# A change to a kernel

A Trainium2 kernel in raw Bass. Each change is traced through the code before it is run; then its result is given, and at the end why.

## The inputs

From the reference program:

~~~python
kernel_name = 'mk_prb_d1_jaxref_r8_dc11f1'
_drawn_inputs = setup_inputs
def setup_inputs(seed: int=0):
    np.random.seed(seed)
    _w = jnp.asarray
    def _L0_attn_setup():
        import jax, jax.numpy as jnp
        import numpy as np
        D_MODEL = 128
        SCALE = float(np.sqrt(D_MODEL))
        key = jax.random.key(seed)
        k1, k2, k3 = jax.random.split(key, 3)
        input_data = jax.random.normal(k1, (4, 256, D_MODEL), dtype=jnp.float32)
        qk = jax.random.normal(k2, (D_MODEL, D_MODEL), dtype=jnp.float32) / SCALE
        ov = jax.random.normal(k3, (D_MODEL, D_MODEL), dtype=jnp.float32) / SCALE
        return {'input_data': input_data, 'qk': qk, 'ov': ov}
    _L0_attn_in = _L0_attn_setup()
    def _L0_ffn_setup():
        import jax, jax.numpy as jnp
        import numpy as np
        B, S, D, F, E = (8, 128, 128, 512, 8)
        EPS = 1e-05
        key = jax.random.key(seed)
        ks = jax.random.split(key, 4)
        s = 0.02
        return {'input_features': jax.random.normal(ks[0], (B, S, D), jnp.float32), 'centroids': jax.random.normal(ks[1], (E, D), jnp.float32) * 0.1, 'ln_g': jnp.ones((E, D), jnp.float32), 'ln_b': jnp.zeros((E, D), jnp.float32), 'w1': jax.random.normal(ks[2], (E, D, F), jnp.float32) * s, 'b1': jnp.zeros((E, F), jnp.float32), 'w2': jax.random.normal(ks[3], (E, F, D), jnp.float32) * s, 'b2': jnp.zeros((E, D), jnp.float32)}
    _L0_ffn_in = _L0_ffn_setup()
    _d = {'L0_attn_input_data': _L0_attn_in['input_data'], 'L0_attn_qk': _L0_attn_in['qk'], 'L0_attn_ov': _L0_attn_in['ov'], 'L0_ffn_centroids': _L0_ffn_in['centroids'], 'L0_ffn_ln_g': _L0_ffn_in['ln_g'], 'L0_ffn_ln_b': _L0_ffn_in['ln_b'], 'L0_ffn_w1': _L0_ffn_in['w1'], 'L0_ffn_b1': _L0_ffn_in['b1'], 'L0_ffn_w2': _L0_ffn_in['w2'], 'L0_ffn_b2': _L0_ffn_in['b2']}
    _x0 = _d['L0_attn_input_data']
    _d['L0_attn_input_data'] = jax.random.normal(jax.random.fold_in(jax.random.key(seed), 1), (2, 2048, 128), dtype=_x0.dtype)
    del _x0
    return _d
def setup_inputs(seed=0):
    import zlib
    import numpy as np
    out = dict(_drawn_inputs(seed))
    spreads = {'L0_ffn_ln_g': (1.0, 0.6),
     'L0_ffn_ln_b': (0.0, 2.0),
     'L0_ffn_b1': (0.0, 0.635),
     'L0_ffn_b2': (0.0, 0.1)}
    factors = {}
    for name, (base, spread) in spreads.items():
        noise = np.random.default_rng([zlib.crc32(name.encode()), seed]).standard_normal(out[name].shape)
        drawn = base * np.exp(spread * noise) if base else spread * noise
        out[name] = jnp.asarray(drawn.astype(out[name].dtype))
    for name, factor in factors.items():
        out[name] = (out[name] * factor).astype(out[name].dtype)
    return out
~~~

## The kernel

This version passes the check below. Parts that the changes do not touch are left out, as marked.

~~~python
import concourse.bass as bass
from concourse import mybir
from contextlib import ExitStack
F32 = mybir.dt.float32
F16 = mybir.dt.float16
BF16 = mybir.dt.bfloat16
I32 = mybir.dt.int32
U32 = mybir.dt.uint32
ALU = mybir.AluOpType
ACT = mybir.ActivationFunctionType
AX = mybir.AxisListType
P = 128
EPS = 1e-5
W_SCALE = 16.0
QK_SCALE = 64.0
SHIFT = 32.0
MASK = -1e30
LAST = P - 1
def flat(ap):
    return ap.rearrange("p a b -> p (a b)")
def build(nc, x, qk, ov, cent, ln_g, ln_b, w1, b1, w2, b2, sorted_x, sorted_y, out):
    B, S, D = x.shape
    E, _, F = w1.shape
    assert D == P
    N = B * S
    NT = N // P
    GT = 4
    GW = GT * P
    NG = N // GW
    NQ = 4
    BG = S // GW
    BT = S // P
    FC = F // P
    FT = 2
    FW = FT * P
    NS = NT // FT + E
    UNITS = [GT * (g + 1) for g in range(BG)]
    STEPS = sum(UNITS)
    SCALE = float(D) ** -0.5
    x_t = x.rearrange("b (t p) d -> p (b t) d", p=P)
    out_t = out.rearrange("b (t p) d -> p (b t) d", p=P)
    with ExitStack() as ctx:
        def sb(name, shape, dt=F32):
            return ctx.enter_context(nc.sbuf_tensor(name, shape, dt))
        def sem(name):
            return ctx.enter_context(nc.semaphore(name))
        x_sb = sb("x_sb", [P, NT, P])
# ... lines 48 to 83 left out
        CT = sb("CT", [P, P])
# ... lines 85 to 114 left out
        zero = sb("zero", [P, 2 * P], F16)
        row_max = sb("row_max", [P, GT, BG])
        row_m = sb("row_m", [P, GT])
        neg_max = sb("neg_max", [P, GT, P], F16)
        p_sb = sb("p_sb", [P, 2, GW])
        p_hi = sb("p_hi", [P, 2, GW], F16)
        p_lo = sb("p_lo", [P, 2, GW], F16)
        oT = sb("oT", [P, GW])
        inv_den = sb("inv_den", [P, 2, 2])
        xs_sb = sb("xs_sb", [P, 2, FT, 2 * P], F16)
# ... lines 125 to 129 left out
        psum = ctx.enter_context(nc.psum_tensor("psum", [P, 8, 512], F32))
# ... lines 131 to 140 left out
        s_dve = sem("s_dve")
# ... lines 142 to 193 left out
        s_sum = sem("s_sum")
# ... lines 195 to 210 left out
        def tile(t, i, n=P):
            return flat(t[:, bass.ds(i, 1), :])
        def most(t, g):
            return t[:, bass.ds(g * GT, GT), 0:LAST]
        xn_g, hi_g, lo_g, x_g = (t[:].rearrange("p (g t) d -> p g (t d)", t=GT) for t in (xn, xa_hi, xa_lo, x_sb))
        w1_flat, w2_flat = (flat(t[:]) for t in (w1_hl, w2_hl))
        hidden_ps = [psum[:, 2 * u:2 * u + 2, :].rearrange("p a b -> p (a b)") for u in range(2)]
        def cols(t, i, n=GW):
            return t[:, bass.ds(i * n, n)]
        def wait(eng, s, n):
            if not isinstance(n, int) or n > 0:
                eng.wait_ge(s, n)
        LAGS = 4
        class Tick:
            def __init__(self, reg, n):
                self.reg, self.n = reg, n
            def __add__(self, k):
                return Tick(self.reg, self.n + k)
            def __sub__(self, k):
                return Tick(self.reg, self.n - k)
        def of(t):
            return t.n if isinstance(t.reg, int) else t.reg + t.n
        def par(t):
            return t.n % 2
        def is_in(t):
            return not isinstance(t.reg, int) or 0 <= t.n < NG
        def ticks(eng, tick):
            for n in range(LAGS):
                tick(Tick(0, n))
            with eng.Fori(LAGS // 2, NG // 2) as r:
                for u in range(2):
                    tick(Tick(r * 2, u))
            for n in range(NG, NG + LAGS + 1):
                tick(Tick(0, n))
        DIAG_UNITS = ((0, 1), (2, 3, 4), (5, 6, 7), ())
        wide = [P, NT, E]
        def linked(eng, s):
            steps = [0]
            def link(ins):
                steps[0] += 1
                ins.then_inc(s, 1)
                eng.wait_ge(s, steps[0])
            return link
        def choose_experts(eng):
            link = linked(eng, s_choose)
            eng.wait_ge(s_affp, NG)
            link(eng.tensor_copy(flat(aff[:]), bank[7][:, 0:NT * E]))
            eng.tensor_reduce(amax[:], aff[:], AX.X, ALU.max).then_inc(s_amax, 1)
            eng.wait_ge(s_amax, 1)
            link(eng.tensor_tensor(hit[:], aff[:], amax[:, :].unsqueeze(2).broadcast_to(wide), ALU.is_equal))
            link(eng.tensor_tensor(hit[:], hit[:], rank_w[:, :].unsqueeze(1).broadcast_to(wide), ALU.mult))
            link(eng.tensor_reduce(posf[:], hit[:], AX.X, ALU.max))
            link(eng.tensor_tensor(onehot[:], hit[:], posf[:, :].unsqueeze(2).broadcast_to(wide), ALU.is_equal))
            eng.tensor_copy(onehot16[:], onehot[:]).then_inc(s_onehot, 1)
        def block_experts(eng):
            eng.wait_ge(s_base, 1)
            link = linked(eng, s_blocks)
            link(eng.tensor_tensor(slot_hit[:], slot[:], base[0:1, :].unsqueeze(1).broadcast_to([1, NS, E]), ALU.is_ge))
            link(eng.tensor_reduce(tile_ef[:], slot_hit[:], AX.X, ALU.add))
            eng.tensor_scalar(tile_e[:, 0:NS], tile_ef[:], -1.0, None, ALU.add).then_inc(s_tile_e, 1)
# ... lines 271 to 301 left out
        def _(sp):
# ... lines 303 to 318 left out
            def block_of(t, k):
                return (t[bass.ds(k, 1), :, :, :]).rearrange("k p t d -> p (k t) d")
            def load_sorted(k, u):
                sp.dma_start(xs_sb[:, u, :, :], block_of(src, k)).then_inc(s_xs[u], 16)
            def store_sorted(k, u):
                sp.wait_ge(s_ysb, k + 1)
                sp.dma_start(block_of(dst, k), y_sb[:, u, :].rearrange("p (t d) -> p t d", d=P)).then_inc(s_yst[u], 16)
            def move(k, u):
                if not isinstance(k, int) or k < NS:
                    wait(sp, s_tr, k - 1)
                    load_sorted(k, u)
                if not isinstance(k, int) or k >= 4:
                    store_sorted(k - 4, u)
            for k in range(4):
                move(k, k % 2)
            with sp.Fori(2, NS // 2) as r:
                for u in range(2):
                    move(r * 2 + u, u)
# ... lines 337 to 346 left out
        def _(pool):
# ... lines 348 to 357 left out
            pool.iota(rank_w[:], pattern=[[-1, E]], base=E, channel_multiplier=0,
                      allow_small_or_imprecise_dtypes=True).then_inc(s_const, 1)
            pool.iota(slot[:], pattern=[[1, NS], [0, E]], base=0, channel_multiplier=0,
                      allow_small_or_imprecise_dtypes=True).then_inc(s_const, 1)
            n = 12
            pool.wait_ge(s_const, n)
# ... lines 364 to 389 left out
                               pattern=[[-1, P]], channel_multiplier=0).then_inc(s_const, 1)
            def tick(t):
                if is_in(t):
                    pool.wait_ge(s_xa, of(t) + 1)
                    u = par(t)
                    if is_in(t - 2):
                        wait(pool, s_x2lo, of(t) - 1)
                    r2 = rs[:, 1, bass.ds(of(t) * GT, GT)].unsqueeze(2).broadcast_to([P, GT, P])
                    pool.tensor_tensor(out=x2_f[:, u, :, :],
                                       in0=xn[:, bass.ds(of(t) * GT, GT), :], in1=r2, op=ALU.mult).then_inc(s_x2f, 1)
                if is_in(t - 1):
                    g = of(t - 1)
                    pool.wait_ge(s_xahi, g + 1)
                    pool.tensor_tensor(out=most(xa_lo, g), in0=most(xn, g), in1=most(xa_hi, g),
                                       op=ALU.subtract).then_inc(s_xalo, 1)
                    pool.wait_ge(s_x2hi, g + 1)
                    to = x2[:, bass.ds(g * GT, GT), :]
                    pool.tensor_tensor(out=to[:, :, P:2 * P - 1], in0=x2_f[:, 1 - par(t), :, 0:LAST],
                                       in1=to[:, :, 0:LAST], op=ALU.subtract).then_inc(s_x2lo, 1)
            ticks(pool, tick)
            def base(b):
                with pool.Fori(b * BG, (b + 1) * BG) as g:
                    pool.tensor_tensor(out=tile(x_g, g, GW), in0=tile(x_g, g, GW), in1=tile(xn_g, g, GW),
                                       op=ALU.add).then_inc(s_basep, 1)
            base(0)
            place_tokens(pool)
            pool.wait_ge(s_x2lo, NG)
            pool.wait_ge(s_zeroed, 16)
            for i in range(NT):
                pool.indirect_dma_start(out=sorted_x[:, :], out_offset=bass.IndirectOffsetOnAxis(
                    ap=pos[:, i:i + 1], axis=0), in_=x2[:, i, :], in_offset=None).then_inc(s_scat, 16)
            base(1)
            pool.wait_ge(s_basep, NG)
            for u in range(2):
                pool.wait_ge(s_yst[u], 16 * NS // 2)
            for i in range(NT):
                pool.indirect_dma_start(out=yg[:, i, :], out_offset=None, in_=sorted_y[:, :],
                                        in_offset=bass.IndirectOffsetOnAxis(
                                            ap=pos[:, i:i + 1], axis=0)).then_inc(s_gath, 16)
            pool.wait_ge(s_gath, 16 * NT)
            yg_g = yg[:].rearrange("p (g t) d -> p g (t d)", t=GT)
            with pool.Fori(0, NG - 1) as g:
                y = yg[:, bass.ds(g * GT, GT), :]
                pool.tensor_tensor(out=y, in0=y, in1=alpha[:, bass.ds(g * GT, GT)].unsqueeze(2).broadcast_to([P, GT, P]),
                                   op=ALU.mult).then_inc(s_yal, 1)
                pool.wait_ge(s_yal, g + 1)
                pool.wait_ge(s_att, g * 2 + 2)
                pool.tensor_tensor(out=tile(x_g, g, GW), in0=tile(x_g, g, GW), in1=tile(yg_g, g, GW),
                                   op=ALU.add).then_inc(s_sum, 1)
        N_CONST = 23
        N_SMALL = 9
        H = NT // NQ
        @block.vector
        def _(v):
            chain = [0]
            def link(ins):
                chain[0] += 1
                ins.then_inc(s_dve, 1)
                v.wait_ge(s_dve, chain[0])
            def statistics(h):
                v.wait_ge(s_xin[h], 16 * NG // NQ)
                for t in range(h * H, (h + 1) * H):
                    v.bn_stats(stats[:, t, :], x_sb[:, t, :]).then_inc(s_bn, 1)
                v.wait_ge(s_bn, (h + 1) * H)
                for t in range(h * H, (h + 1) * H):
                    v.bn_aggr(mv[:, t, :], stats[:, t, :]).then_inc(s_ag, 1)
                v.wait_ge(s_ag, (h + 1) * H)
            def variances(h):
                a = slice(h * H, (h + 1) * H)
                var = mv[:, a, 1:2].rearrange("p a b -> p (a b)")
                link(v.tensor_scalar(vs[:, 0, 0, a], var, EPS, None, ALU.add))
                link(v.reciprocal(nw[:, 0, 0, a], vs[:, 0, 0, a]))
                link(v.tensor_tensor(nw[:, 0, 1, a], nw[:, 0, 0, a], var, ALU.mult))
                v.tensor_scalar(vs[:, 0, 1, a], nw[:, 0, 1, a], EPS, None, ALU.add).then_inc(s_dve_roots, 1)
            def inverse_roots(h):
                a = slice(h * H, (h + 1) * H)
                v.wait_ge(s_actc, h + 1)
                v.wait_ge(s_dve_roots, h + 1)
                link(v.reciprocal(rs[:, :, a], vs[:, 1, :, a]))
                link(v.tensor_tensor(nw[:, 0, :, a], rs[:, :, a], rs[:, :, a], ALU.mult))
                link(v.tensor_tensor(nw[:, 1, :, a], nw[:, 0, :, a], vs[:, 0, :, a], ALU.mult))
                link(v.tensor_scalar(nw[:, 0, :, a], nw[:, 1, :, a], -0.5, 1.5, ALU.mult, ALU.add))
                link(v.tensor_tensor(rs[:, :, a], rs[:, :, a], nw[:, 0, :, a], ALU.mult))
            statistics(0)
            variances(0)
            v.wait_ge(s_const, N_CONST)
            v.wait_ge(s_small, 1)
            v.tensor_copy(smallT[:], bank[0][:, 0:24]).then_inc(s_smallc, 1)
            v.tensor_copy(U_sb[:], bank[1][:, 0:P]).then_inc(s_smallc, 1)
            v.tensor_copy(ovC[:, 0:P], bank[2][:, 0:P]).then_inc(s_smallc, 1)
            v.tensor_copy(ovC[:, P:P + 1], ident[:, LAST:P]).then_inc(s_smallc, 1)
            inverse_roots(0)
            def folded():
                v.wait_ge(s_small, 2)
                v.tensor_scalar(G_hi[:], bank[3][:, 0:P], QK_SCALE, None, ALU.mult).then_inc(s_halves, 1)
                v.tensor_scalar(cent_hi[:], bank[4][:, 0:E], QK_SCALE, None, ALU.mult).then_inc(s_halves, 1)
                v.wait_ge(s_halves, 2)
                v.scalar_tensor_tensor(out=G_lo[:], in0=bank[3][:, 0:P], scalar=QK_SCALE, in1=G_hi[:],
                                       op0=ALU.mult, op1=ALU.subtract).then_inc(s_smallc, 1)
                v.scalar_tensor_tensor(out=cent_lo[:], in0=bank[4][:, 0:E], scalar=QK_SCALE, in1=cent_hi[:],
                                       op0=ALU.mult, op1=ALU.subtract).then_inc(s_smallc, 1)
            def b1_halves():
                v.wait_ge(s_b1hi, 1)
                link(v.scalar_tensor_tensor(out=b1_hl[:], in0=b1_sb[:], scalar=W_SCALE, in1=b1_hi[:],
                                            op0=ALU.mult, op1=ALU.subtract))
                v.tensor_copy(b1_hl[0:E, :], b1_hi[0:E, :]).then_inc(s_b1, 1)
            def tick(t):
                if is_in(t):
                    g, grp = of(t), [P, GT, P]
                    on = bass.ds(g * GT, GT)
                    to = xn[:, on, :]
                    v.tensor_tensor(to, x_sb[:, on, :], mv[:, on, 0:1].broadcast_to(grp), ALU.subtract).then_inc(s_centred, 1)
                    v.wait_ge(s_centred, g + 1)
                    v.tensor_tensor(to, to, rs[:, 0, on].unsqueeze(2).broadcast_to(grp), ALU.mult).then_inc(s_xa, 1)
                if is_in(t - 1):
                    g = of(t - 1)
                    v.wait_ge(s_w2hi, g + 1)
                    v.scalar_tensor_tensor(out=tile(w2_hl, g)[:, F:2 * F], in0=w2_raw[:, par(t - 1), :], scalar=W_SCALE,
                                           in1=tile(w2_hl, g)[:, 0:F], op0=ALU.mult, op1=ALU.subtract).then_inc(s_w2lo, 1)
                if is_in(t - 2):
                    g = of(t - 2)
                    v.wait_ge(s_w1hi, g + 1)
                    v.scalar_tensor_tensor(out=tile(w1_hl, g)[:, F:2 * F], in0=bank[5 + par(t)][:], scalar=W_SCALE,
                                           in1=tile(w1_hl, g)[:, 0:F], op0=ALU.mult, op1=ALU.subtract).then_inc(s_w1lo, 1)
                if is_in(t):
                    g = of(t)
                    A = A_e[:, par(t), :]
                    v.tensor_scalar(A, CT[:], smallT[:, bass.ds(g + E, 1)], None, ALU.mult).then_inc(s_Aw, 1)
                    v.wait_ge(s_Aw, g + 1)
                    v.tensor_copy(A[:, LAST:P], smallT[:, bass.ds(g + 2 * E, 1)]).then_inc(s_Ae, 1)
                if is_in(t - 4):
                    g = of(t - 4)
                    v.wait_ge(s_qhi, g + 1)
                    v.scalar_tensor_tensor(out=cols(qT_lo, g), in0=bank[2 + par(t)][:], scalar=1.0 / QK_SCALE,
                                           in1=cols(qT_hi, g), op0=ALU.mult, op1=ALU.subtract).then_inc(s_qlo, 1)
                if isinstance(t.reg, int) and t.n == 0:
                    folded()
                    b1_halves()
                if isinstance(t.reg, int) and t.n < NQ:
                    if t.n:
                        inverse_roots(t.n)
                    if t.n + 1 < NQ:
                        statistics(t.n + 1)
                        variances(t.n + 1)
            ticks(v, tick)
            v.wait_ge(s_b2hi, 1)
            link(v.scalar_tensor_tensor(out=b2_lo[:], in0=b2_sb[:], scalar=W_SCALE, in1=b2_hi[:],
                                        op0=ALU.mult, op1=ALU.subtract))
            link(v.tensor_copy(b2_hl[:], b2_lo[:]))
            v.tensor_copy(b2_hl[0:1, :], b2_hi[0:1, :]).then_inc(s_b2, 1)
            def reduce_unit(n, par, i, c, width, wait_extra=None):
                v.wait_ge(s_max_mm, n + 1)
                v.tensor_reduce(row_max[:, i, c:c + 1] if isinstance(c, int) else row_max[:, i, bass.ds(c, 1)],
                                bank[2 + par][:, 0:width], AX.X, ALU.max).then_inc(s_max, 1)
            def row_maxima(b, g, units_done):
                v.wait_ge(s_max, units_done)
                if g:
                    link(v.tensor_reduce(row_m[:], row_max[:, :, 0:g + 1], AX.X, ALU.max))
                    m = row_m[:]
                else:
                    m = row_max[:, :, 0]
                v.tensor_scalar(neg_max[:, :, LAST], m, -1.0, SHIFT, ALU.mult, ALU.add).then_inc(s_neg, 1)
            def shift(b, g):
                v.wait_ge(s_negT, b * BG + g + 1)
                q = qT_hi[96:P, (b * BG + g) * GW:(b * BG + g + 1) * GW]
                v.tensor_tensor(q, q, bank[5][96:P, :], ALU.add).then_inc(s_shift, 1)
            def weights_low(n, par, off):
                v.wait_ge(s_exp, n + 1)
                wait(v, s_pvlo, n - 1)
                v.tensor_tensor(p_lo[:, par, off:GW], p_sb[:, par, off:GW], p_hi[:, par, off:GW],
                                ALU.subtract).then_inc(s_plo, 1)
            def quotients(b, g):
                for f in range(2):
                    n = (b * BG + g) * 2 + f
                    v.wait_ge(s_basep, b * BG + g + 1)
                    v.wait_ge(s_fin, n + 1)
                    o = bank[6 + f][:, 0:2 * (P + 1)].rearrange("p (t d) -> p t d", t=2)
                    wait(v, s_att, n - 1)
                    link(v.reciprocal(inv_den[:, f, :], o[:, :, P]))
                    for t in range(2):
                        dst = x_sb[:, (b * BG + g) * GT + f * 2 + t, :]
                        ins = v.scalar_tensor_tensor(out=dst, in0=o[:, t, 0:P], scalar=inv_den[:, f, t:t + 1], in1=dst,
                                                     op0=ALU.mult, op1=ALU.add)
                    ins.then_inc(s_att, 1)
            def first_maxima(b):
                n0 = b * STEPS
                for i in range(GT):
                    reduce_unit(n0 + i, i % 2, i, 0, (i + 1) * P)
                row_maxima(b, 0, n0 + GT)
                if b == 0:
                    choose_experts(v)
                shift(b, 0)
            def attention(b):
                n0 = b * STEPS
                u0 = n0 + GT
                for g in range(BG):
                    more = g + 1 < BG
                    def unit(k):
                        i, c = k % GT, g + k // GT
                        reduce_unit(u0 + g * GT + k, i % 2, i, c, GW if c == g else (i + 1) * P)
                    if g:
                        with v.Fori(0, g) as c:
                            for i in range(GT):
                                if more:
                                    reduce_unit(c * GT + (u0 + i), i % 2, i, c, GW)
                                weights_low(c * GT + (n0 + i), i % 2, 0)
                    for i in range(GT):
                        units = DIAG_UNITS[i] if more else ()
                        for k in units[:1]:
                            unit(k)
                        if more and i == GT - 1:
                            u0 += GT * (g + 2)
                            row_maxima(b, g + 1, u0)
                        weights_low(n0 + g * GT + i, i % 2, i * P)
                        for k in units[1:]:
                            unit(k)
                    if more:
                        shift(b, g + 1)
                    n0 += GT * (g + 1)
                    quotients(b, g)
            def ffn():
                def lows(k, u):
                    v.wait_ge(s_hhi, k + 1)
                    v.scalar_tensor_tensor(out=h_lo[:, u, :], in0=hidden_ps[u], scalar=0.0, in1=h_hi[:, u, :],
                                           op0=ALU.max, op1=ALU.subtract).then_inc(s_hlo, 1)
                def turned(k, u):
                    v.wait_ge(s_tr, k + 1)
                    v.tensor_copy(x2T[:, u, :], bank[6 + u][:].bitcast(F16)[:, 0:2 * FW]).then_inc(s_x2T, 1)
                turned(0, 0)
                turned(1, 1)
                lows(0, 0)
                turned(2, 0)
                lows(1, 1)
                turned(3, 1)
                with v.Fori(1, NS // 2 - 1) as r:
                    for u in range(2):
                        lows(r * 2 + u, u)
                        turned(r * 2 + (u + 2), u)
                for u in range(2):
                    lows(NS - 2 + u, u)
            def last_group():
                v.wait_ge(s_gath, 16 * NT)
                v.wait_ge(s_att, 2 * NG)
                for i in range((NG - 1) * GT, NT):
                    ins = v.scalar_tensor_tensor(out=x_sb[:, i, :], in0=yg[:, i, :], scalar=alpha[:, i:i + 1],
                                                 in1=x_sb[:, i, :], op0=ALU.mult, op1=ALU.add)
                ins.then_inc(s_sum_last, 1)
            first_maxima(0)
            attention(0)
            block_experts(v)
            v.wait_ge(s_actc, NQ + 1)
            link(v.tensor_scalar(eneg[:], eneg[:], 1.0, None, ALU.add))
            link(v.reciprocal(alpha[:], eneg[:]))
            ffn()
            first_maxima(1)
            attention(1)
            last_group()
        @block.scalar
        def _(a):
            for dst, src in ((small[0:8, :], cent), (small[8:16, :], ln_g), (small[16:24, :], ln_b),
                             (qk_sb[:], qk), (ov_sb[:], ov),
                             (b1_sb[0:E, :], b1), (b1_sb[E:2 * E, :], b1),
                             (b2_sb[0:1, :], b2.rearrange("(o e) f -> o (e f)", o=1)),
                             (b2_sb[1:2, :], b2.rearrange("(o e) f -> o (e f)", o=1))):
                a.dma_start(dst, src).then_inc(s_win, 16)
            def roots(h):
                t = slice(h * H, (h + 1) * H)
                a.wait_ge(s_dve_roots, h + 1)
                a.activation(vs[:, 1, :, t], vs[:, 0, :, t], ACT.Sqrt).then_inc(s_actc, 1)
            roots(0)
            a.wait_ge(s_win, 16 * N_SMALL)
            a.activation(b1_hi[:], b1_sb[:], ACT.Copy, scale=W_SCALE).then_inc(s_b1hi, 1)
            def tick(t):
                if is_in(t):
                    g = of(t)
                    a.wait_ge(s_xa, g + 1)
                    a.activation(most(xa_hi, g), most(xn, g), ACT.Copy).then_inc(s_xahi, 1)
                    u = par(t)
                    a.wait_ge(s_wl[1][u], (g - u) * 8 + 16)
                    a.activation(tile(w2_hl, g)[:, 0:F], w2_raw[:, u, :], ACT.Copy, scale=W_SCALE).then_inc(s_w2hi, 1)
                if isinstance(t.reg, int) and t.n + 1 < NQ:
                    roots(t.n + 1)
                if is_in(t - 2):
                    g = of(t - 2)
                    a.wait_ge(s_kp, g + 1)
                    for half, to, s in ((0, kT_hi, s_khi), (1, kT_lo, s_klo)):
                        a.activation(cols(to, g), bank[par(t)][:].bitcast(F16)[:, half * GW:(half + 1) * GW],
                                     ACT.Copy).then_inc(s, 1)
                if is_in(t - 1):
                    g = of(t - 1)
                    a.wait_ge(s_w1p, g + 1)
                    a.activation(tile(w1_hl, g)[:, 0:F], bank[5 + par(t - 1)][:], ACT.Copy, scale=W_SCALE).then_inc(s_w1hi, 1)
                    a.wait_ge(s_x2f, g + 1)
                    a.activation(x2[:, bass.ds(g * GT, GT), 0:LAST], x2_f[:, par(t - 1), :, 0:LAST], ACT.Copy).then_inc(s_x2hi, 1)
                if is_in(t - 3):
                    g = of(t - 3)
                    a.wait_ge(s_qp, g + 1)
                    a.activation(cols(qT_hi, g), bank[2 + par(t - 3)][:], ACT.Copy, scale=1.0 / QK_SCALE).then_inc(s_qhi, 1)
            ticks(a, tick)
            a.activation(b2_hi[:], b2_sb[:], ACT.Copy, scale=W_SCALE).then_inc(s_b2hi, 1)
            def counts():
                a.wait_ge(s_cnt, 1)
                a.activation(flat(cum[:, 0, :, :]), bank[5][:, NT * E:2 * NT * E], ACT.Copy).then_inc(s_cntc, 1)
                a.activation(flat(below[:]), bank[5][:, 0:NT * E], ACT.Copy).then_inc(s_cntc, 1)
            def exp_step(n, par, off):
                a.wait_ge(s_sc, n + 1)
                wait(a, s_pv, n - 1)
                wait(a, s_plo, n - 1)
                a.activation(p_hi[:, par, off:GW], bank[par][:, off:GW], ACT.Exp, scale=SCALE).then_inc(s_phi, 1)
                a.activation(p_sb[:, par, off:GW], bank[par][:, off:GW], ACT.Exp, scale=SCALE).then_inc(s_exp, 1)
            def attention(b):
                n0 = b * STEPS
                for g in range(BG):
                    if g:
                        with a.Fori(0, g) as c:
                            for i in range(GT):
                                exp_step(c * GT + (n0 + i), i % 2, 0)
                    if b == 0 and g == 1:
                        counts()
                    for i in range(GT):
                        exp_step(n0 + g * GT + i, i % 2, i * P)
                    n0 += GT * (g + 1)
                    a.wait_ge(s_pvlo, n0)
                    if b * BG + g:
                        a.wait_ge(s_fin, 2 * (b * BG + g))
                    a.activation(oT[:], bank[4][:], ACT.Copy).then_inc(s_oT, 1)
            def ffn():
                def highs(k, u):
                    a.wait_ge(s_z, k + 1)
                    a.activation(h_hi[:, u, :], hidden_ps[u], ACT.Relu).then_inc(s_hhi, 1)
                def rows(k, u):
                    a.wait_ge(s_y, k + 1)
                    if not isinstance(k, int) or k >= 2:
                        a.wait_ge(s_yst[u], (k - u) * 8)
                    a.activation(y_sb[:, u, :], bank[4 + u][:, 0:FT * P], ACT.Copy,
                                 scale=1.0 / (W_SCALE * W_SCALE)).then_inc(s_ysb, 1)
                highs(0, 0)
                for k in range(2):
                    highs(k + 1, (k + 1) % 2)
                    rows(k, k % 2)
                with a.Fori(1, NS // 2 - 1) as r:
                    for u in range(2):
                        highs(r * 2 + (u + 1), 1 - u)
                        rows(r * 2 + u, u)
                highs(NS - 1, 1)
                rows(NS - 2, 0)
                rows(NS - 1, 1)
            attention(0)
            a.wait_ge(s_amax, 1)
            a.activation(eneg[:], amax[:], ACT.Exp, scale=-1.0 / QK_SCALE).then_inc(s_actc, 1)
            ffn()
            attention(1)
        @block.tensor
        def _(pe):
            pe.wait_ge(s_const, N_CONST)
            pe.wait_ge(s_win, 16 * N_SMALL)
            mm = pe.matmul
            pe.transpose(bank[0][:, 0:24], small[:], ident[0:24, 0:24])
            mm(bank[1][:, 0:P], qk_sb[:], CT[:], start=True, stop=True)
            mm(bank[2][:, 0:P], CT[:], ov_sb[:], start=True, stop=True).then_inc(s_small, 1)
            pe.wait_ge(s_smallc, 4)
            mm(bank[4][:, 0:E], CT[:], smallT[:, 0:E], start=True, stop=True)
            mm(bank[3][:, 0:P], U_sb[:], CT[:], start=True, stop=True).then_inc(s_small, 1)
            pe.wait_ge(s_smallc, 6)
            def tick(t):
                if is_in(t - 3):
                    g = of(t - 3)
                    pe.wait_ge(s_klo, g + 1)
                    if is_in(t - 5):
                        pe.wait_ge(s_qlo, g - 1)
                    q = bank[2 + par(t - 3)][:]
                    mm(q, G_hi[:], cols(kT_hi, g), start=True, stop=False)
                    mm(q, G_hi[:], cols(kT_lo, g), start=False, stop=False)
                    mm(q, G_lo[:], cols(kT_hi, g), start=False, stop=True).then_inc(s_qp, 1)
                    for i in range(GT):
                        hi, lo = (k[:, bass.ds(g * GW + i * P, P)] for k in (kT_hi, kT_lo))
                        to = bank[7][:, bass.ds(g * (GT * E) + i * E, E)]
                        mm(to, hi, cent_hi[:], start=True, stop=False)
                        mm(to, hi, cent_lo[:], start=False, stop=False)
                        m = mm(to, lo, cent_hi[:], start=False, stop=True)
                    m.then_inc(s_affp, 1)
                if is_in(t - 2):
                    g = of(t - 2)
                    pe.wait_ge(s_xalo, g + 1)
                    for half, x16 in enumerate((xa_hi, xa_lo)):
                        for i in range(GT):
                            c = half * GW + i * P
                            m = pe.transpose(bank[par(t)][:].bitcast(F16)[:, c:c + P], tile(x16, g * GT + i), ident16[:])
                    m.then_inc(s_kp, 1)
                if is_in(t):
                    g, u = of(t), par(t)
                    pe.wait_ge(s_Ae, g + 1)
                    pe.wait_ge(s_b1, 1)
                    pe.wait_ge(s_wl[0][u], (g - u) * 8 + 16)
                    if is_in(t - 2):
                        pe.wait_ge(s_w1lo, g - 1)
                    mm(bank[5 + u][:], A_e[:, u, :], w1_raw[:, u, :], start=True, stop=False)
                    mm(bank[5 + u][:], tile(pick_b1, g), b1_hl[:], start=False, stop=True).then_inc(s_w1p, 1)
            ticks(pe, tick)
            pe.wait_ge(s_w1lo, E)
            pe.wait_ge(s_qlo, NG)
            def counts():
                pe.wait_ge(s_onehot, 1)
                oh = flat(onehot16[:])
                mm(bank[5][:, 0:NT * E], upper[:], oh, start=True, stop=True)
                mm(bank[5][:, NT * E:2 * NT * E], ones16[:], oh, start=True, stop=True).then_inc(s_cnt, 1)
            def max_unit(n, b, g, par, i, c, width):
                wait(pe, s_max, n - 1)
                q = (b * BG + g) * GW + i * P
                diag = width is not None
                w = width or GW
                dst = bank[2 + par][:, 0:w]
                first = mm(dst, qT_hi[:, q:q + P], kT_hi[:, bass.ds(c * GW + b * S, w)], start=True, stop=not diag)
                if diag:
                    mm(bank[2 + par][:, w - P:w], ident16[:], mask_qk[:], start=False, stop=True).then_inc(s_max_mm, 1)
                else:
                    pe_last[0].then_inc(s_max_mm, 1)
            pe_last = [None]
            def mmk(*args, **kw):
                pe_last[0] = pe.matmul(*args, **kw)
                return pe_last[0]
            mm = mmk
            def shift(b, g):
                nth = b * BG + g
                if nth == 2:
                    pe.wait_ge(s_cntc, 2)
                pe.wait_ge(s_neg, nth + 1)
                for i in range(GT):
                    t = mm(bank[5][:, i * P:(i + 1) * P], neg_max[:, i, :], ident16[:], start=True, stop=True)
                t.then_inc(s_negT, 1)
            def scores(n, b, g, par, j, off):
                wait(pe, s_exp, n - 1)
                q = slice((b * BG + g) * GW + off, (b * BG + g + 1) * GW)
                k = bass.ds(j * P + b * S, P) if not isinstance(j, int) else slice(b * S + j * P, b * S + (j + 1) * P)
                dst = bank[par][:, off:GW]
                mm(dst, kT_hi[:, k], qT_hi[:, q], start=True, stop=False)
                mm(dst, kT_hi[:, k], qT_lo[:, q], start=False, stop=False)
                diag = isinstance(j, int) and j >= g * GT
                mm(dst, kT_lo[:, k], qT_hi[:, q], start=False, stop=not diag)
                if diag:
                    mm(bank[par][:, off:off + P], ident16[:], mask_kq[:], start=False, stop=True)
                pe_last[0].then_inc(s_sc, 1)
            def rows(t, b, j):
                return tile(t, j + b * BT)
            def weighted(n, b, g, par, j, off):
                first = isinstance(j, int) and j == 0
                if first:
                    wait(pe, s_oT, b * BG + g)
                pe.wait_ge(s_phi, n + 1)
                to, w = bank[4][:, off:GW], p_hi[:, par, off:GW]
                mm(to, rows(xa_hi, b, j), w, start=first, stop=False, skip_group_check=True)
                mm(to, rows(xa_lo, b, j), w, start=False, stop=False, skip_group_check=True).then_inc(s_pv, 1)
            def weighted_low(n, b, g, par, j, off):
                pe.wait_ge(s_plo, n + 1)
                last = isinstance(j, int) and j == g * GT + GT - 1
                mm(bank[4][:, off:GW], rows(xa_hi, b, j), p_lo[:, par, off:GW], start=False, stop=last,
                   skip_group_check=True).then_inc(s_pvlo, 1)
            def project(b, g):
                nth = b * BG + g
                if nth == 0:
                    pe.wait_ge(s_choose, 1)
# ... lines 851 to 853 left out
                for f in range(2):
                    for t in range(2):
                        i = f * 2 + t
                        m = mm(bank[6 + f][:, t * (P + 1):(t + 1) * (P + 1)], oT[:, i * P:(i + 1) * P], ovC[:],
                               start=True, stop=True)
                    m.then_inc(s_fin, 1)
            def first_maxima(b):
                for i in range(GT):
                    max_unit(b * STEPS + i, b, 0, i % 2, i, 0, (i + 1) * P)
                shift(b, 0)
            def attention(b):
                n0 = b * STEPS
                u0 = n0 + GT
                for g in range(BG):
                    more = g + 1 < BG
                    def unit(k):
                        i, c = k % GT, g + k // GT
                        max_unit(u0 + g * GT + k, b, g + 1, i % 2, i, c, None if c == g else (i + 1) * P)
                    def step(c, i, first=False):
                        j = c * GT + i
                        on = isinstance(c, int) and c == g
                        units = DIAG_UNITS[i] if more and on else ()
                        if not (on and i == GT - 1):
                            scores(j + (n0 + 1), b, g, (i + 1) % 2, j + 1, (i + 1) * P if on else 0)
                        if more and not on:
                            max_unit(j + u0, b, g + 1, i % 2, i, c, None)
                        for k in units[:1]:
                            unit(k)
                        if first and g:
                            project(b, g - 1)
                        if not first:
                            weighted_low(j + (n0 - 1), b, g, (i + 1) % 2, j - 1, (i - 1) * P if on and i else 0)
                        for k in units[1:2]:
                            unit(k)
                        weighted(j + n0, b, g, i % 2, j, i * P if on else 0)
                        for k in units[2:]:
                            unit(k)
                    pe.wait_ge(s_shift, b * BG + g + 1)
                    scores(n0, b, g, 0, 0, 0)
                    for i in range(GT - 1 if g else GT):
                        step(0, i, first=(i == 0))
                    if g > 1:
                        with pe.Fori(1, g) as c:
                            step(c - 1, GT - 1)
                            for i in range(GT - 1):
                                step(c, i)
                    if b == 0 and g == 1:
                        counts()
                    if g:
                        step(g - 1, GT - 1)
                        for i in range(GT):
                            step(g, i)
                    if more:
                        shift(b, g + 1)
                    u0 += GT * (g + 2)
                    n0 += GT * (g + 1)
                    weighted_low(n0 - 1, b, g, 1, g * GT + GT - 1, (GT - 1) * P)
                project(b, BG - 1)
            def ffn():
                pe.wait_ge(s_tile_e, 1)
                pe.wait_ge(s_b2, 1)
                def turn(k, u):
                    wait(pe, s_x2T, k - 1)
                    pe.wait_ge(s_xs[u], (k - u) * 8 + 16)
                    for half in range(2):
                        for t in range(FT):
                            m = pe.transpose(bank[6 + u][:].bitcast(F16)[:, half * FW + t * P:half * FW + (t + 1) * P],
                                             xs_sb[:, u, t, half * P:(half + 1) * P], ident16[:])
                    m.then_inc(s_tr, 1)
                def hidden(k, u, e):
                    pe.wait_ge(s_x2T, k + 1)
                    wait(pe, s_hlo, k - 1)
                    for c in range(FC):
                        dst = hidden_ps[u][:, c * FW:(c + 1) * FW]
                        hi = w1_flat[:, bass.ds(e * (2 * F) + c * P, P)]
                        lo = w1_flat[:, bass.ds(e * (2 * F) + (F + c * P), P)]
                        mm(dst, hi, x2T[:, u, 0:FW], start=True, stop=False)
                        mm(dst, hi, x2T[:, u, FW:2 * FW], start=False, stop=False)
                        m = mm(dst, lo, x2T[:, u, 0:FW], start=False, stop=True)
                    m.then_inc(s_z, 1)
                def output(k, u, e):
# ... lines 935 to 937 left out
                    for t in range(FT):
                        mm(to[t], row16[:], b2_hl[:, bass.ds(e * P, P)], start=(t == 0), stop=False, skip_group_check=True)
                    for c in range(FC):
                        hi = w2_flat[:, bass.ds(e * (2 * F) + c * P, P)]
                        lo = w2_flat[:, bass.ds(e * (2 * F) + (F + c * P), P)]
                        for t in range(FT):
                            at = slice(c * FW + t * P, c * FW + (t + 1) * P)
                            mm(to[t], h_hi[:, u, at], hi, start=False, stop=False, skip_group_check=True)
                            mm(to[t], h_hi[:, u, at], lo, start=False, stop=False, skip_group_check=True)
                            m = mm(to[t], h_lo[:, u, at], hi, start=False, stop=(c == FC - 1), skip_group_check=True)
                    m.then_inc(s_y, 1)
                def experts(k, n=4):
                    _, values = nc.values_load_multi_w_load_instructions(
                        tile_e[0:1, bass.ds(k, n)], engines=[mybir.EngineType.PE], min_val=0, max_val=E - 1,
                        skip_runtime_bounds_check_because="a count of at most E experts, less one")
                    return values
                def round2(k, last=False):
                    e = experts(k)
                    for u in range(2):
                        output(k + u, u, e[u])
                        if not (isinstance(k, int) and k + u + 2 >= NS):
                            hidden(k + u + 2, u, e[u + 2])
                        if not (isinstance(k, int) and k + u + 3 >= NS):
                            turn(k + u + 3, 1 - u)
                turn(0, 0)
# ... lines 963 to 967 left out
                round2(0)
                with pe.Fori(1, NS // 2 - 2) as r:
                    round2(r * 2)
                round2(NS - 4)
# ... lines 972 to 975 left out
            pe.wait_ge(s_max, STEPS)
            pe.wait_ge(s_att, 2 * BG)
            ffn()
            pe.wait_ge(s_hlo, NS)
# ... lines 980 to 982 left out
_INS = ['L0_attn_input_data', 'L0_attn_qk', 'L0_attn_ov', 'L0_ffn_centroids', 'L0_ffn_ln_g', 'L0_ffn_ln_b',
        'L0_ffn_w1', 'L0_ffn_b1', 'L0_ffn_w2', 'L0_ffn_b2']
def kernel(**inputs):
    import numpy as _np
    import concourse.bacc as _bacc
    from concourse import mybir as _mybir
    from concourse.bass_utils import run_bass_kernel_spmd as _run
    nc = _bacc.Bacc("TRN2", target_bir_lowering=False, num_devices=1)
    arrays, args = {}, []
    for name in _INS:
        a = _np.ascontiguousarray(inputs[name])
        arrays[f"in_{name}"] = a
        args.append(nc.dram_tensor(f"in_{name}", a.shape, _mybir.dt.from_np(a.dtype), kind="ExternalInput").ap())
    B, S, D = inputs['L0_attn_input_data'].shape
    E = inputs['L0_ffn_w1'].shape[0]
    rows = B * S + E * 256
    args.append(nc.dram_tensor("sorted_x", (rows, 2 * D), _mybir.dt.float16, kind="Internal").ap())
    args.append(nc.dram_tensor("sorted_y", (rows, D), _mybir.dt.float32, kind="Internal").ap())
    args.append(nc.dram_tensor("out", (B, S, D), _mybir.dt.float32, kind="ExternalOutput").ap())
# ... lines 1002 to 1005 left out
~~~

## The check

Each version is built for the chip and then run in the instruction-level simulator with its race detector on. The run must end, and the outputs must be finite and agree with the reference within bounds. A version can fail by a data race, a semaphore race, a deadlock, NaN or inf, wrong values, a read of memory that it has not written, or a refusal by the build. The simulator fills memory that was never written with NaN and refuses most reads of bytes that still belong to an earlier tile.

## Change 1, to the kernel above

~~~diff
--- before.py
+++ after.py
@@ -587,12 +587,18 @@
                     def unit(k):
                         i, c = k % GT, g + k // GT
                         reduce_unit(u0 + g * GT + k, i % 2, i, c, GW if c == g else (i + 1) * P)
+                    def chunk(c, first=False):
+                        for i in range(GT):
+                            if more:
+                                reduce_unit(c * GT + (u0 + i), i % 2, i, c, GW)
+                            weights_low(c * GT + (n0 + i), i % 2, 0)
+                            if first and i == 0:
+                                quotients(b, g - 1)
                     if g:
-                        with v.Fori(0, g) as c:
-                            for i in range(GT):
-                                if more:
-                                    reduce_unit(c * GT + (u0 + i), i % 2, i, c, GW)
-                                weights_low(c * GT + (n0 + i), i % 2, 0)
+                        chunk(0, first=True)
+                    if g > 1:
+                        with v.Fori(1, g) as c:
+                            chunk(c)
                     for i in range(GT):
                         units = DIAG_UNITS[i] if more else ()
                         for k in units[:1]:
@@ -606,7 +612,7 @@
                     if more:
                         shift(b, g + 1)
                     n0 += GT * (g + 1)
-                    quotients(b, g)
+                quotients(b, BG - 1)
             def ffn():
                 def lows(k, u):
                     v.wait_ge(s_hhi, k + 1)
~~~

### Trace

1. The diff, in order.
   - Hunk 1a: inside the vector engine's `attention(b)`, a Python helper `chunk(c, first)` holds the old loop body (`reduce_unit`, `weights_low`). It adds `quotients(b, g - 1)` after `i == 0` when `first`. Touched: `row_max`, banks 2/3, `p_lo`, `p_sb`, `p_hi`, `s_max_mm`, `s_max`, `s_exp`, `s_pvlo`, `s_plo`.
   - Hunk 1b: `with v.Fori(0, g)` becomes a static `chunk(0, first=True)` plus `v.Fori(1, g)` when `g > 1`.
   - Hunk 2: `quotients(b, g)` at the end of each group goes. `quotients(b, BG - 1)` follows the group loop. Touched: banks 6/7, `inv_den`, `x_sb`, `s_basep`, `s_fin`, `s_att`, `s_dve`.

2. Is every quotient still computed once? S = 2048 and GW = 512, so BG = 4 and NG = 8. For b = 0, g = 1, 2, 3 call quotients 0, 1, 2, and the tail calls quotient 3. For b = 1 the same gives nth 4, 5, 6, 7. At g = 0 the guard `if g:` prevents a call with -1. `n = (b * BG + g) * 2 + f` runs 0..15 in order, so the `s_att` total is 16 as before.

3. Do the unit numbers keep their values? `chunk` is a closure over `n0`, `u0`, `g`, `more`, and every call precedes `u0 += GT * (g + 2)`.
   - g = 1: n0 = 4, u0 = 12. The chunk uses units 12..15 and steps 4..7; the diagonal units are 16..23.
   - g = 2: n0 = 12, u0 = 24. Chunk 0 gives units 24..27 and steps 12..15, the one loop trip c = 1 gives 28..31 and 16..19, then diagonal 32..39.
   - g = 3: n0 = 24, `more` false, so only `weights_low` 24..27, then c = 1, 2 gives 28..35 and the diagonal 36..39.

   STEPS = 40, which matches. With c an int, `reduce_unit` takes `row_max[:, i, c:c + 1]`, a [P, 1] slice like the `bass.ds` one.

4. `link` counts statically: `chain[0] += 1`, then `v.wait_ge(s_dve, chain[0])`. Would a link fall inside a register loop and repeat a stale count? `quotients` holds `link(v.reciprocal(...))`, but it is called only where `first` is true, in `chunk(0, first=True)`, and at the tail, both outside any `Fori`. `chunk(c)` in the loop has `first=False`. Emission order equals execution order, so the counts stay in step.

5. Does the new order deadlock at the start of group g? Vector order is now `shift(b,g)`, `reduce_unit(u0)`, `weights_low(n0)`, `quotients(b,g-1)`, `reduce_unit(u0+1)`. Take g = 1.
   - `reduce_unit(12)` waits for `s_max_mm` >= 13. PE issues `max_unit(12)` in `step(0, 0, first=True)` ahead of `project(b, 0)`; it waits for `s_max` >= 11, and units 0..11 are reduced.
   - `weights_low(4)` waits for `s_exp` >= 5 and `s_pvlo` >= 3. Exp step 4 needs `s_sc` >= 5, from `scores(n0, ...)` issued straight after `s_shift`, plus `s_pv` >= 3 and `s_plo` >= 3, all group 0 work.
   - Before it, ACT copies `oT` after `s_pvlo` >= 4; PE's `weighted_low(3)` sits at the end of group 0 and needs `s_plo` >= 4, which was given before `shift(0,1)`.
   - `quotients(0,0)` waits for `s_fin` >= 1, 2. PE's `project(0,0)` needs `oT`, already available as shown.

   None of the work ahead of the quotient needs the quotient.

6. The later groups: ACT at the end of group g waits for `s_fin` >= 2*(b*BG+g), given by `project(b,g-1)` in PE's first step of group g. At g = 3 that is 6, posted early in the group. With `more` false, vector's first work is `weights_low(24)`, needing exp 24 and `s_pvlo` >= 23, satisfied by group 2. At the tail, PE runs `project(b, 3)` after its last `weighted_low`, and vector waits there. For b = 0, PE then waits for `s_att` >= 8 before `ffn()`, which quotient n = 7 posts. No cycle.

7. Part of `project` is omitted (lines 851 to 853), so its bank 6/7 reuse wait is unseen. Can PE overwrite a bank before the delayed read? `project(b, g)` rewrites what `quotients(b, g-1)` read. For g < 3, PE must first pass `s_shift` >= b*BG+g+2, issued by vector after that quotient, since `shift(b,g+1)` follows the chunks. For g = 3, PE passes `s_plo` for the last step, issued by vector after quotient 2. The Trainium skill's PSUM page says vector queues are strict FIFO; this is a queue fact, while the completion count is `s_att`. Any `s_att` threshold the passing `project(nth)` could use is at most 2*nth, as quotient nth itself needs its `s_fin`; the value 2*nth is reached in group nth's first chunk, before PE reaches `project(nth)`. So such a wait neither hangs nor weakens.

8. The relocated waits are `s_basep`, `s_fin`, `s_att` and the reciprocal's `s_dve`. Did the two instructions now ahead of them depend on them?
   - `reduce_unit(u0)` overwrites `row_max[:, 0, 0]`. Its earlier reader in `row_maxima(b, g)` for g >= 1 is under `link`, which waited for completion. The g = 0 direct reader is followed by `shift`, which waits for `s_negT`, itself behind `s_neg`.
   - Its bank 2 read is behind `s_max_mm`, and PE's next write there, `max_unit(u0+2)`, waits for `s_max` >= u0+1.
   - `weights_low(n0)` writes `p_lo[:, 0]`, last read by `weighted_low(n0-2)`: `s_pvlo` >= n0-1 closes it. Its inputs are behind `s_exp`, and ACT's rewrite is behind `s_plo`.

9. Inside the moved quotient: `wait(v, s_att, n - 1)` covers the previous readers of `inv_den[:, f, :]` at n-2, and the reciprocal is linked before the scalar is read. This matters because the vector engine page warns that the drain does not make a read-after-write of a per-partition scalar safe. `x_sb` group nth is behind `s_basep` >= nth+1, so the Pool addition has landed. The reads of bank 6 and 7 follow `s_fin` n+1, posted on the last matmul of each bank; PE's neighbours meanwhile use banks 0 to 4, and f = 1 writes bank 7 while bank 6 is read.

10. Other consumers: Pool waits for `s_att` >= g*2+2 and `last_group` for 2*NG, with counts unchanged and only later. `quotients(0,0)` needs `s_basep` >= 1, from `base(0)`, which Pool runs ahead of `place_tokens` (omitted); `base(1)` relative to b = 1 is not altered. `choose_experts` and `block_experts` keep their places. No shape, dtype or allocation changes.

11. Weighing: no fault was found. The riskiest access is the delayed read of banks 6/7 against the next `project`, kept apart by PE's dependence on `s_shift` or `s_plo` issued after the quotient and by any `s_att` wait staying satisfiable. The static `s_dve` chain, the other hazard, is closed by `first=False` inside the `Fori`. The forecast is a pass, with residual risk in the unseen lines of `project`.

Verdict before the run: it passes the check (chance of passing: 93 in 100).

### Result

The version passed the check.

## Why change 1 passed

A near version failed with a data race:

~~~text
RaceCondition: Single-core race (core 0)
READ(x_sb) without proper synchronization with prior op WRITE(x_sb) which is DVE instruction #375, but this READ is only synchronized with DVE instructions through #350.
Prior Instruction I-1479 : DVE TensorScalarPtr wait:S[s_dve]>=52 out=[dt.float32@x_sb_set+2048:[[4096, 128], [1, 128]]] in=[dt.float32@psum_set+3072:[[4096, 128], [1, 128]], dt.float32@inv_den_set:[[4, 128], [1, 1]], dt.float32@x_sb_set+2048:[[4096, 128], [1, 128]]] op0=AluOpType.mult reverse0=False op1=AluOpType.add reverse1=False apply_transpose=False is_tensor_scalar_addr=False is_scalar_tensor_tensor=True is_tensor_tensor_scan=False negate_second_output=False 
[cut]
~~~

From that version to this one:

~~~diff
--- before.py
+++ after.py
@@ -588,13 +588,13 @@
                         i, c = k % GT, g + k // GT
                         reduce_unit(u0 + g * GT + k, i % 2, i, c, GW if c == g else (i + 1) * P)
-                    def chunk(c):
+                    def chunk(c, first=False):
                         for i in range(GT):
                             if more:
                                 reduce_unit(c * GT + (u0 + i), i % 2, i, c, GW)
                             weights_low(c * GT + (n0 + i), i % 2, 0)
-                            if isinstance(c, int) and i == 0:
+                            if first and i == 0:
                                 quotients(b, g - 1)
                     if g:
-                        chunk(0)
+                        chunk(0, first=True)
                     if g > 1:
                         with v.Fori(1, g) as c:
~~~

The easiest place to break is the number of quotient calls, because `s_att` carries only a count. `if first and i == 0:` allows one call in each pass g = 1, 2, 3 of a batch, from `chunk(0, first=True)`, and the tail call `quotients(b, BG - 1)` serves the last group, so each group adds 2 and Pool's `pool.wait_ge(s_att, g * 2 + 2)` stands for its own group.

The near version tested `isinstance(c, int)`. At g = 2, `v.Fori(1, g)` has one trip. Its message implies that this trip yields a Python int, so `quotients(b, 1)` ran twice.

The count confirms it. Before `first_maxima(1)` the `s_dve` links are 12 in `variances`, 20 in `inverse_roots`, 1 for b1, 2 for b2, 3 in `row_maxima`, 8 in quotients and 2 for alpha: 48. One more `row_maxima` and the first reciprocal of b = 1 give 50. The message prints `wait:S[s_dve]>=52`, exactly one duplicated call more.

Its write is `x_sb_set+2048`, tile 16, group 4, from bank 6 (`psum_set+3072`). With 2 surplus increments, `s_att` is 10 after group 3, so Pool's wait for 10 passes before group 4 is written. The reader is cut off; Pool's addition is likely. The rule, one increment pair per group, comes from the code; the missing order comes from the message.

The trace in hindsight. The forecast was right. Steps 2 and 4 decided it: each quotient once, with `first=False` inside the loop. Step 3 noted "the one loop trip c = 1" but did not see that such a trip can give an int, which `first` makes harmless.

Step 7 is false where it says 2*nth "is reached in group nth's first chunk": group 4 is b = 1, g = 0 and has no chunk, and `s_att` reaches 8 in the tail `quotients(b, BG - 1)` of b = 0. PE's `pe.wait_ge(s_att, 2 * BG)` covers that case.

Step 7 also guessed at a wait in the omitted lines of `project`, and step 10 rested on the omitted `place_tokens`. The pass settles both doubts for the simulator; a chip was not run.

To carry over. When a body shared by static calls and a `Fori` adds to a counting semaphore, count its calls per group with one-trip loops included, and choose the once-only call by an explicit flag, not by whether the index is a Python int.
